# A change to a kernel

A Trainium2 kernel in Tile for eight cores. Each change is traced through the code before it is run; then its result is given, and at the end why.

## The inputs

From the reference program:

~~~python
kernel_name = 'mk_decoder_preln_d1_seqx_r4_133749'
~~~

The reference program's inputs, by name, type and shape, before any split over the cores:

~~~text
x: bfloat16 [8, 256, 512]
ctx_2048: bfloat16 [8, 256, 512]
L0_attn_Wq: bfloat16 [512, 2048]
L0_attn_Wk: bfloat16 [512, 512]
L0_attn_Wv: bfloat16 [512, 512]
L0_attn_Wo: bfloat16 [2048, 512]
L0_attn_bo: bfloat16 [512]
L0_xattn_ssm_kernel: bfloat16 [32, 512]
L0_xattn_D: bfloat16 [32]
L0_ffn_w_gate_up: bfloat16 [4096, 512]
L0_ffn_w_proj: bfloat16 [512, 2048]
~~~

## The kernel

This version passes the check below.

~~~python
import ml_dtypes
import numpy as np
import concourse.bass as bass
import concourse.tile as tile
from concourse import libnrt, mybir
from concourse.kernels.custom_comms.mesh import tile_mesh_allgather_device
F32 = mybir.dt.float32
BF = mybir.dt.bfloat16
I16 = mybir.dt.int16
ALU = mybir.AluOpType
ACTF = mybir.ActivationFunctionType
GROUPS = [list(range(8))]
NTZ = 4
LIMIT = 1e19
def input_shard_spec():
    eight = ("core_a", "core_b", "hbm")
    return {
        "x": (eight, None, None),
        "ctx_2048": (eight, None, None),
        "L0_ffn_w_gate_up": (eight, None),
        "L0_ffn_w_proj": (None, eight),
    }
def _consts():
    bf = ml_dtypes.bfloat16
    d = np.arange(128) % 64
    inv = 1.0 / 10000.0 ** ((d // 2 * 2) / 64.0)
    ang = inv[:, None] * np.arange(256)[None, :]
    cs = np.stack([np.cos(ang), np.cos(ang), np.sin(ang), np.sin(ang)], 1)
    rot = np.zeros((128, 128), np.float32)
    for i in range(64):
        rot[2 * i + 1, 2 * i] = -1.0
        rot[2 * i, 2 * i + 1] = 1.0
    ident = np.eye(128, dtype=np.float32)
    pw_ = np.zeros((128, 128), np.float32)
    for i in range(128):
        pw_[i, i % 64 * 2 + i // 64] = 1.0
    mats = np.concatenate([rot, ident, pw_], 1).astype(bf)
    slope = 2.0 ** (-(np.arange(1, 33) * 8.0 / 32))
    pos = np.arange(256.0)
    def split(v):
        hi = v.astype(np.float32).astype(bf)
        lo = (v - hi.astype(np.float64)).astype(np.float32).astype(bf)
        return hi, lo
    qa = np.zeros((4, 32, 256), bf)
    ka = np.zeros((4, 8, 256), bf)
    sh, sl = split(slope)
    bh, bl = split(-slope[:, None] * pos[None, :])
    qa[0], qa[1] = sh[:, None], sl[:, None]
    qa[2], qa[3] = bh, bl
    ka[0] = ka[1] = pos.astype(bf)[None, :]
    ka[2] = ka[3] = np.ones(256, bf)
    return cs.astype(bf), mats, qa, ka
class Buf:
    def __init__(self, pool, shape, dt, name, tag=None, bufs=1):
        self.args = (pool, shape, dt, name)
        self.tag, self.bufs = (id(pool), tag or name), bufs
        self.users, self.tile = [], None
    def __getitem__(self, k):
        if self.tile is None:
            pool, shape, dt, name = self.args
            self.tile = pool.tile(shape, dt, name=name, tag=self.tag[1], bufs=self.bufs)
        return self.tile[k]
class Order:
    def __init__(self):
        self.ops = []
        self.writers, self.readers = {}, {}
        self.pri = 0
        self.drain = None
    def __call__(self, eng, cost, fn, r=(), w=(), pri=None, lat=0.2):
        deps = set()
        k = len(self.ops)
        for x in r:
            deps.update(self.writers.get(x, ()))
            self.readers.setdefault(x, []).append(k)
        for x in w:
            deps.update(self.writers.get(x, ()))
            deps.update(self.readers.get(x, ()))
        for x in w:
            self.writers[x] = [k]
            self.readers[x] = []
        deps.discard(k)
        bufs = [x for x in dict.fromkeys((*r, *w)) if isinstance(x, Buf)]
        for x in bufs:
            x.users.append(k)
        self.ops.append((eng, cost, fn, deps, bufs, (self.pri if self.drain is None else min(self.pri, self.drain)) if pri is None else pri, lat))
    def order(self):
        n = len(self.ops)
        end, start = [None] * n, [None] * n
        free = {}
        held, left = {}, {}
        for o in self.ops:
            for b in o[4]:
                left[b] = len(b.users)
        todo = sorted(range(n), key=lambda k: (self.ops[k][5], k))
        now, seq = 0.0, []
        freed = {}
        while todo:
            moved, nxt = False, float("inf")
            busy = set()
            for k in todo:
                eng, cost, fn, deps, bufs, pri, lat = self.ops[k]
                if eng in busy:
                    continue
                engs = eng if isinstance(eng, tuple) else (eng,)
                t = free.get(eng, 0.0)
                ok = True
                for d in deps:
                    if end[d] is None:
                        ok = False
                        break
                    e2 = self.ops[d][0]
                    t = max(t, end[d] + (self.ops[d][6] if e2 != eng else (0.0 if eng in ("PE", "DMA") else 0.07)))
                if not ok:
                    continue
                need = [b for b in bufs if left[b] == len(b.users)]
                for b in need:
                    a = held.setdefault(b.tag, [])
                    if len(a) >= b.bufs:
                        o = a[-b.bufs]
                        if left[o]:
                            ok = False
                            break
                        t = max(t, freed[o])
                if not ok:
                    continue
                if t > now + 1e-9:
                    nxt = min(nxt, t)
                    continue
                for b in need:
                    held[b.tag].append(b)
                start[k], end[k] = t, now + cost
                for e in engs:
                    free[e] = max(now, free.get(e, 0.0)) + cost
                for b in bufs:
                    left[b] -= 1
                    if not left[b]:
                        freed[b] = max(end[u] for u in b.users)
                seq.append(k)
                todo.remove(k)
                moved = True
                break
            if not moved:
                assert nxt < float("inf"), ("no operation can start", now, [(k, self.ops[k][0], self.ops[k][5], self.ops[k][4] and self.ops[k][4][-1].args[3]) for k in todo[:12]])
                now = nxt
        self.end = end
        return seq
def kernel(tc: tile.TileContext, ins: dict, outs: list) -> None:
    nc = tc.nc
    cs_np, mats_np, qa_np, ka_np = _consts()
    cs_d = nc.inline_tensor(cs_np, name="c_cs")
    mats_d = nc.inline_tensor(mats_np, name="c_mats")
    qa_d = nc.inline_tensor(qa_np, name="c_qa")
    ka_d = nc.inline_tensor(ka_np, name="c_ka")
    x, ctx = ins["x"], ins["ctx_2048"]
    Wq, Wk, Wv, Wo, bo = (ins["L0_attn_" + n] for n in ("Wq", "Wk", "Wv", "Wo", "bo"))
    ker, Dv = ins["L0_xattn_ssm_kernel"], ins["L0_xattn_D"]
    wgu, wpr = ins["L0_ffn_w_gate_up"], ins["L0_ffn_w_proj"]
    out = outs[0]
    V, S, G, T, Y = nc.vector, nc.scalar, nc.gpsimd, nc.tensor, nc.sync
    kpad_d = nc.dram_tensor("kpad", [32, 640], BF)
    with (
        tc.sbuf_pool(name="st", bufs=1) as P1,
        tc.sbuf_pool(name="tmp", bufs=2) as P2,
        tc.psum_pool(name="ps", bufs=1) as PS,
        tc.manual_schedule(),
    ):
        op = Order()
        def t1(shape, dt, name, tag=None):
            return Buf(P1, shape, dt, name, tag, 1)
        def t2(shape, dt, name, tag=None, bufs=2):
            return Buf(P2, shape, dt, name, tag, bufs)
        def bank(shape, dt, name, tag):
            return Buf(PS, shape, dt, name, tag, {"cx": 2, "ps": 3}.get(tag, 1))
        def pe(n, fn, r, w):
            op("PE", n * 0.52e-3, fn, r, w)
        def load(dst, ap, src, nbytes, key=None, eng=Y, r=()):
            op("DMA", nbytes / 330e3, lambda: eng.dma_start(out=ap(), in_=src()), r, [dst] if key is None else [key, *([dst] if isinstance(dst, Buf) else [])], lat=1.6)
        K1 = 1024
        xs = t1([128, 2, 512], BF, "xs")
        gun = t1([128, 4, 512], BF, "gun", "f2")
        mats = t1([128, 384], BF, "mats")
        wk = t1([128, 4, 512], BF, "wk", "f0")
        wpn = t1([128, 4, 256], BF, "wpn", "h0")
        cs = t1([128, 4, 256], BF, "cs", "h3")
        wq = [t1([128, 4, 512], BF, f"wq{c}", f"w{c}") for c in range(4)]
        qr = t1([68, 32, 256], BF, "qr", "big1")
        kr = t1([68, 8, 256], BF, "kr")
        kp = t1([32, 640], BF, "kp")
        dsb = t1([32, 1], BF, "dsb")
        wv = t1([128, 4, 512], BF, "wv", "f1")
        cxn = t1([128, 2, 512], BF, "cxn", "h1")
        bob = t1([1, 512], BF, "bob")
        wqv = Wq.rearrange("(b p) c -> p b c", p=128)
        def gload(dst, ap, src, key):
            op("POOL", 0.5, lambda: G.dma_start(out=ap(), in_=src()), (), [key], lat=2.5)
        for b in range(2):
            load(xs, (lambda b: lambda: xs[:, b])(b), (lambda b: lambda: x[0, b * 128:(b + 1) * 128])(b), 128 * K1, key=("xs", b))
        XS = [("xs", 0), ("xs", 1)]
        load(mats, lambda: mats[:], lambda: mats_d[:, :], 96 * K1)
        load(wk, lambda: wk[:], lambda: Wk.rearrange("(b p) c -> p b c", p=128), 512 * K1)
        load(gun, lambda: gun[:], lambda: wgu.rearrange("(b p) d -> p b d", p=128), 512 * K1)
        load(cs, lambda: cs[:], lambda: cs_d[:, :, :], 256 * K1)
        def loadq(c):
            load(wq[c], lambda: wq[c][:], lambda: wqv[:, :, c * 512:(c + 1) * 512], 512 * K1)
        loadq(0)
        load(wv, lambda: wv[:], lambda: Wv.rearrange("(b p) c -> p b c", p=128), 512 * K1)
        load(wpn, lambda: wpn[:], lambda: wpr.rearrange("(b p) h -> p b h", p=128), 256 * K1)
        loadq(1)
        load(cxn, lambda: cxn[:], lambda: ctx[0].rearrange("(b p) d -> p b d", p=128), 256 * K1)
        loadq(2)
        loadq(3)
        gload(kp, lambda: kp[:, 128:640], lambda: ker[:, :], kp)
        gload(dsb, lambda: dsb[:], lambda: Dv.rearrange("(p o) -> p o", o=1), dsb)
        gload(qr, lambda: qr[64:68], lambda: qa_d[:, :, :], "qa")
        gload(kr, lambda: kr[64:68], lambda: ka_d[:, :, :], "ka")
        gload(bob, lambda: bob[:], lambda: bo.rearrange("(o c) -> o c", o=1), bob)
        def rot():
            return mats[:, 0:128]
        def idb():
            return mats[:, 128:256]
        def pwt():
            return mats[:, 256:384]
        neg30 = t1([128, 1], F32, "neg30")
        mhalf = t1([128, 1], F32, "mhalf")
        o2048 = t1([128, 1], BF, "o2048")
        v1 = t1([128, 2, 8, 65], BF, "v1")
        ones1 = t1([1, 128], BF, "ones1")
        warm = t1([128, 512], BF, "warm", "h2")
        op("DVE", 0.3, lambda: V.memset(warm[:], 0.0), (), [warm])
        op("DVE", 0.05, lambda: V.memset(neg30[:], -30.0), (), [neg30])
        op("DVE", 0.05, lambda: V.memset(mhalf[:], -0.5), (), [mhalf])
        op("DVE", 0.05, lambda: V.memset(o2048[:], 1.0 / 2048), (), [o2048])
        op("POOL", 0.1, lambda: G.memset(v1[:, :, :, 64:65], 1.0), (), ["v1o"])
        op("POOL", 0.1, lambda: G.memset(ones1[:], 1.0), (), [ones1])
        op("POOL", 0.1, lambda: G.memset(kp[:, 0:128], 0.0), (), ["kpz"])
        pw = bank([128, 512], F32, "pw", "cv")
        def warmup():
            for k in range(13):
                T.matmul(out=pw[:], lhsT=warm[:, 0:128], rhs=warm[:], start=True, stop=True)
        op("PE", 5.2, warmup, [warm], [pw])
        def layernorm(src, dst, rk, wk_, psum=False, flat=None):
            bs = t2([128, 6], F32, "bs")
            mv = t2([128, 2], F32, "mv")
            ve = t2([128, 1], F32, "ve")
            rs = t2([128, 1], F32, "rs")
            op("DVE", 0.6, lambda: V.bn_stats(out=bs[:], in_=(flat or src)()), rk, [bs])
            op("DVE", 0.08, lambda: V.bn_aggr(out=mv[:], in_=bs[:]), [bs], [mv])
            op("DVE", 0.07, lambda: V.tensor_scalar(out=ve[:], in0=mv[:, 1:2], scalar1=1e-5, scalar2=None, op0=ALU.add), [mv], [ve])
            op("POOL", 0.51, lambda: G.tensor_tensor(out=rs[:], in0=ve[:], in1=mhalf[:, 0:1], op=ALU.pow), [ve, mhalf], [rs])
            op("DVE", 0.72 if psum else 0.33, lambda: V.tensor_scalar(out=dst(), in0=src(), scalar1=mv[:, 0:1], scalar2=rs[:], op0=ALU.subtract, op1=ALU.mult), [*rk, mv, rs], wk_)
        op.pri = 0
        xnT = t1([128, 4, 256], BF, "xnT")
        def ln1(b):
            xn = t2([128, 512], BF, "xn")
            layernorm(lambda: xs[:, b], lambda: xn[:], [("xs", b)], [xn])
            pt = bank([128, 4, 128], BF, "pt", "cx")
            def tr():
                for d in range(4):
                    T.transpose(out=pt[:, d], in_=xn[:, d * 128:(d + 1) * 128], identity=idb())
            pe(512, tr, [xn, mats], [pt])
            op("DVE", 0.33, lambda: V.tensor_copy(out=xnT[:, :, b * 128:(b + 1) * 128], in_=pt[:]), [pt], [("xnT", b)])
        ln1(0)
        ln1(1)
        XN = [("xnT", 0), ("xnT", 1)]
        def rope(ps, dst, key, fast=False):
            qb = t2([128, 2, 256], BF, "qb", bufs=3)
            pr = bank([128, 2, 256], F32, "pr", "pr")
            ta = t2([128, 2, 256], BF, "ta", bufs=3)
            tb = t2([128, 2, 256], BF, "tb")
            op.drain = 9
            op("ACT", 0.48, lambda: S.copy(out=qb[:], in_=ps[:]), [ps], [qb])
            pe(512, lambda: T.matmul(out=pr[:], lhsT=rot(), rhs=qb[:], start=True, stop=True), [qb, mats], [pr])
            if fast:
                op("DVE", 0.335, lambda: V.tensor_tensor(out=ta[:], in0=qb[:], in1=cs[:, 0:2], op=ALU.mult), [qb, cs], [ta])
            else:
                op("POOL", 1.11, lambda: G.tensor_tensor(out=ta[:], in0=qb[:], in1=cs[:, 0:2], op=ALU.mult), [qb, cs], [ta])
            op("DVE", 0.6, lambda: V.tensor_tensor(out=tb[:], in0=pr[:], in1=cs[:, 2:4], op=ALU.mult), [pr, cs], [tb])
            op("DVE", 0.335, lambda: V.tensor_tensor(out=dst(0), in0=ta[0:64], in1=tb[0:64], op=ALU.add), [ta, tb], [(key, 0)])
            op("DVE", 0.335, lambda: V.tensor_tensor(out=dst(1), in0=ta[64:128], in1=tb[64:128], op=ALU.add), [ta, tb], [(key, 1)])
            op.drain = None
        def proj(name, lhs, keys, tag="pq"):
            pk = bank([128, 2, 256], F32, name, tag)
            def mm():
                for j in range(2):
                    for d in range(4):
                        T.matmul(out=pk[:, j], lhsT=lhs(j, d), rhs=xnT[:, d], start=(d == 0), stop=(d == 3))
            pe(2048, mm, keys + XN, [pk])
            return pk
        def kproj(half):
            pk = proj("pk", lambda j, d: wk[:, d, (half * 2 + j) * 128:(half * 2 + j + 1) * 128], [wk], ("pq", "cv")[half])
            rope(pk, lambda t: kr[0:64].rearrange("p (b t) s -> p t b s", t=2)[:, t, half * 2:half * 2 + 2], f"kr{half}", True)
        def qproj(g):
            pq = proj("pq", lambda j, d: wq[g // 2][:, d, (g * 2 + j) % 4 * 128:((g * 2 + j) % 4 + 1) * 128], [wq[g // 2]])
            rope(pq, lambda t: qr[0:64].rearrange("p (b t) s -> p t b s", t=2)[:, t, g * 2:g * 2 + 2], f"qr{g}", g < 2)
        def vproj(b):
            pv = bank([128, 8, 64], F32, "pv", "ps")
            def mm():
                for d in range(4):
                    T.matmul(out=pv[:], lhsT=xnT[:, d, b * 128:(b + 1) * 128], rhs=wv[:, d], start=(d == 0), stop=(d == 3))
            pe(2048, mm, [wv, *XN], [pv])
            op("ACT", 0.48, lambda: S.copy(out=v1[:, b, :, 0:64], in_=pv[:]), [pv], [("v1", b)])
        ctxT = t1([128, 16, 2, 128], BF, "ctxT")
        rden = t1([128, 2, 32], F32, "rden")
        def probs(g, sb, tb, s_, pair):
            ps = bank([128, 4, 128], F32, "ps", "ps")
            kk = [(f"kr{g // 4}", 0), (f"kr{g // 4}", 1), (f"qr{g}", 0), (f"qr{g}", 1), "qa", "ka"]
            pe(512, lambda: T.matmul(out=ps[:], lhsT=kr[:, g, tb * 128:(tb + 1) * 128], rhs=qr[:, 4 * g:4 * g + 4, s_], start=True, stop=True), kk, [ps])
            op.drain = 9
            op("ACT", 0.48, lambda: S.activation(out=ps[:], in_=ps[:], func=ACTF.Tanh, scale=1.0 / 240), [ps], [ps])
            op("ACT", 0.57, lambda: S.activation(out=pair[:, tb], in_=ps[:], func=ACTF.Exp, scale=30.0, bias=neg30[:]), [ps, neg30, pair], [("pT", g, sb, tb)])
            if tb == sb:
                op("POOL", 0.58, lambda: G.affine_select(out=pair[:, tb], in_=pair[:, tb], pattern=[[0, 4], [1, 128]], compare_op=ALU.is_ge, fill=0.0, base=0, channel_multiplier=-1), [pair, ("pT", g, sb, tb)], [("pT", g, sb, tb)])
            op.drain = None
            return ("pT", g, sb, tb)
        def attn(g, sb):
            nt = sb + 1
            s_ = slice(sb * 128, sb * 128 + 128)
            pc = bank([128, 4, 65], F32, "pc", "cx")
            cn = t2([128, 256], BF, "cn", bufs=2)
            px = bank([128, 2, 128], BF, "px", "cx")
            pTs = [None] * nt
            pair = t2([128, nt, 4, 128], BF, f"pT{sb}", bufs=2)
            for tb in range(nt - 1, -1, -1):
                pTs[tb] = probs(g, sb, tb, s_, pair)
            op.drain = 9
            def mm():
                for h in range(4):
                    for tb in range(nt):
                        T.matmul(out=pc[:, h], lhsT=pair[:, tb, h], rhs=v1[:, tb, g], start=(tb == 0), stop=(tb == nt - 1))
            pe(80 * 4 * nt, mm, ["v1o", pair, *pTs, *[("v1", b) for b in range(nt)]], [pc])
            rk = ("rd", g, sb)
            op("DVE", 0.1, lambda: V.reciprocal(out=rden[:, sb, 4 * g:4 * g + 4], in_=pc[:, :, 64]), [pc], [rk])
            op("DVE", 0.335, lambda: V.tensor_tensor(
                out=cn[:].rearrange("p (h e) -> p h e", h=4), in0=pc[:, :, 0:64],
                in1=rden[:, sb, 4 * g:4 * g + 4].unsqueeze(2).to_broadcast([128, 4, 64]), op=ALU.mult), [pc, rk], [cn])
            def tr():
                for j in range(2):
                    T.transpose(out=px[:, j], in_=cn[:, j * 128:(j + 1) * 128], identity=idb())
            op.drain = 8
            pe(256, tr, [cn, mats], [px])
            if sb:
                op("DVE", 0.2, lambda: V.tensor_copy(out=ctxT[:, 2 * g:2 * g + 2, sb], in_=px[:]), [px], [("ctxT", g, sb)])
            else:
                op("ACT", 0.26, lambda: S.copy(out=ctxT[:, 2 * g:2 * g + 2, sb], in_=px[:]), [px], [("ctxT", g, sb)])
            op.drain = None
        onesb = t1([128, 1], F32, "onesb")
        op("POOL", 0.1, lambda: G.memset(onesb[:], 1.0), (), [onesb])
        ENG4 = (mybir.EngineType.SP, mybir.EngineType.PE, mybir.EngineType.Activation, mybir.EngineType.DVE, mybir.EngineType.Pool)
        def guard(sb, po, redo):
            big = t2([128, 1], F32, "big")
            bad = t2([128, 1], F32, "bad")
            flag = t1([1, 1], mybir.dt.int32, f"flag{sb}")
            pfl = bank([128, 512], F32, "pfl", "cx")
            RD = [("rd", g, sb) for g in range(8)]
            op("DVE", 0.1, lambda: V.reduce_max(out=big[:], in_=rden[:, sb], axis=mybir.AxisListType.X), RD, [big])
            op("DVE", 0.07, lambda: V.tensor_scalar(out=bad[:], in0=big[:], scalar1=LIMIT, scalar2=None, op0=ALU.is_gt), [big], [bad])
            op("PE", 0.1, lambda: T.matmul(out=pfl[0:1, 0:1], lhsT=bad[:], rhs=onesb[:], start=True, stop=True), [bad, onesb], [pfl])
            op("DVE", 0.07, lambda: V.tensor_copy(out=flag[:], in_=pfl[0:1, 0:1]), [pfl], [flag])
            ps = bank([128, 2, 256], F32, "psg", "ps")
            px = bank([128, 2, 128], BF, "pxg", "cx")
            tt = t2([128, 2, 256], F32, "tt", bufs=1)
            pair = t2([128, 2, 2, 128], BF, "pairg", "tb")
            pncn = t2([128, 384], BF, "pncn", "tb")
            mx = t2([128, 2], F32, "mx", bufs=1)
            qs = slice(sb * 128, sb * 128 + 128)
            n = 128 * (sb + 1)
            def heads(g, k):
                pn, cn = pncn[:, 0:n], pncn[:, 256:384]
                qf, kf, vf, cf = (t[:].rearrange(r) for t, r in ((qr, "p h s -> p (h s)"), (kr, "p g s -> p (g s)"), (v1, "p b g e -> p b (g e)"), (ctxT, "p k b s -> p (k b s)")))
                for h in range(2):
                    T.matmul(out=ps[:, h, 0:n], lhsT=qf[:, bass.ds(g * 1024 + (2 * k + h) * 256 + sb * 128, 128)], rhs=kf[:, bass.ds(g * 256, n)], start=True, stop=True)
                S.activation(out=tt[:, :, 0:n], in_=ps[:, :, 0:n], func=ACTF.Tanh, scale=1.0 / 240)
                G.affine_select(out=tt[:, :, qs], in_=tt[:, :, qs], pattern=[[0, 2], [-1, 128]], compare_op=ALU.is_ge, fill=-1e30, base=0, channel_multiplier=1)
                V.reduce_max(out=mx[:], in_=tt[:, :, 0:n], axis=mybir.AxisListType.X)
                V.tensor_scalar(out=mx[:], in0=mx[:], scalar1=-30.0, scalar2=None, op0=ALU.mult)
                for h in range(2):
                    S.activation(out=pn, in_=tt[:, h, 0:n], func=ACTF.Exp, scale=30.0, bias=mx[:, h:h + 1])
                    for tb in range(sb + 1):
                        T.transpose(out=px[:, tb], in_=pn[:, tb * 128:(tb + 1) * 128], identity=idb())
                    V.tensor_copy(out=pair[:, 0:sb + 1, h], in_=px[:, 0:sb + 1])
                pc = ps[:].rearrange("p a b -> p (a b)")[:, 0:130].rearrange("p (h e) -> p h e", h=2)
                for h in range(2):
                    for tb in range(sb + 1):
                        T.matmul(out=pc[:, h], lhsT=pair[:, tb, h], rhs=vf[:, tb, bass.ds(g * 65, 65)], start=(tb == 0), stop=(tb == sb))
                V.reciprocal(out=mx[:], in_=pc[:, :, 64])
                V.tensor_tensor(out=cn.rearrange("p (h e) -> p h e", h=2), in0=pc[:, :, 0:64], in1=mx[:].unsqueeze(2).to_broadcast([128, 2, 64]), op=ALU.mult)
                T.transpose(out=px[:, 0], in_=cn, identity=idb())
                V.tensor_copy(out=cf[:, bass.ds(g * 512 + k * 256 + sb * 128, 128)], in_=px[:, 0])
            def f():
                v = nc.values_load(flag[0:1, 0:1], engines=ENG4, skip_runtime_bounds_check_because="only compared with 0")
                with tc.If(v > 0, preferred_fallthrough_block=False):
                    with tc.For_i(0, 8) as g:
                        heads(g, 0)
                        heads(g, 1)
                    for k in redo:
                        k()
            op(("PE", "ACT", "DVE", "POOL"), 0.8, f, [flag, ps, px, tt, pair, pncn, mx, po, qr, kr, v1, ctxT, mats, *wo], [po])
        mine = t1([128, 3072], BF, "mine")
        qz = t1([128, 2, 24, 64, 2], BF, "qz")
        wsc = t1([128, 2, 48], BF, "wsc")
        def quant_in(src, rk, k0, abs_):
            def f(i, func):
                return lambda: S.activation(out=qz[:, i, k0:k0 + 4].rearrange("p k e g -> p k g e"), in_=src().rearrange("p (k g e) -> p k g e", g=2, e=64), func=func)
            if abs_:
                op("ACT", 0.52, f(0, ACTF.Abs), [rk], [("mk", k0)])
            else:
                op("ACT", 0.52, f(1, ACTF.Sign), [rk], [("sg", k0)])
        def quant_sum(k0, n):
            pa = bank([128, 48], F32, "pabs", "cv")
            def mm():
                for e in range(64):
                    T.matmul(out=pa[:, 0:2 * n], lhsT=idb(), rhs=qz[:, 0, k0:k0 + n, e], start=(e == 0), stop=(e == 63))
            op("PE", 2.0, mm, [mats, *[("mk", k) for k in range(k0, k0 + n, 4)]], [pa])
            c_ = slice(2 * k0, 2 * k0 + 2 * n)
            op("DVE", 0.08, lambda: V.tensor_scalar(out=wsc[:, 0, c_], in0=pa[:, 0:2 * n], scalar1=1.0 / 64, scalar2=1e-8, op0=ALU.mult, op1=ALU.max), [pa], [("wsc", k0)])
            op("DVE", 0.08, lambda: V.tensor_scalar(out=wsc[:, 1, c_], in0=wsc[:, 0, c_], scalar1=0.5, scalar2=None, op0=ALU.mult), [("wsc", k0)], [("wsh", k0)])
        def quant_blocks(k0, sk):
            def sc_(i):
                return wsc[:, i, 2 * k0:2 * k0 + 8].rearrange("p (k o g) -> p k o g", o=1, g=2).to_broadcast([128, 4, 64, 2])
            def tt(o, i0, i1, alu):
                return lambda: V.tensor_tensor(out=qz[:, o, k0:k0 + 4], in0=qz[:, i0, k0:k0 + 4], in1=i1(), op=alu)
            op("DVE", 0.335, tt(0, 0, lambda: sc_(1), ALU.is_gt), [("mk", k0), ("wsh", sk)], [("mk", k0)])
            op("DVE", 0.335, tt(1, 1, lambda: sc_(0), ALU.mult), [("sg", k0), ("wsc", sk)], [("sg", k0)])
            op("DVE", 0.335, tt(1, 1, lambda: qz[:, 0, k0:k0 + 4], ALU.mult), [("mk", k0), ("sg", k0)], [("sg", k0)])
        def quant_t(off, nk, k0, ident, key):
            for k in range(nk):
                qt(off, nk, k0, ident, key, k)
        def qt(off, nk, k0, ident, key, k):
            px = bank([128, 4, 128], BF, "pxq", "cv")
            def tr():
                for b in range(4):
                    T.transpose(out=px[:, b], in_=qz[:, 1, k0 + b * nk + k].rearrange("p e g -> p (e g)"), identity=ident())
            pe(512, tr, [mats, *[("sg", q) for q in range(k0, k0 + 4 * nk, 4)]], [px])
            dst = lambda: mine[:, off + k * 512:off + (k + 1) * 512].rearrange("p (b r) -> p b r", b=4)
            if k % 2:
                op("ACT", 0.48, lambda: S.copy(out=dst(), in_=px[:]), [px], [(key, k)])
            else:
                op("DVE", 0.33, lambda: V.tensor_copy(out=dst(), in_=px[:]), [px], [(key, k)])
        every = t1([128, 8, 3072], BF, "every")
        def gather(lo, hi, rk, key):
            op("DMA", (hi - lo) * 11.65 / 2048, lambda: tile_mesh_allgather_device(tc, every[:, :, lo:hi], mine[:, lo:hi], "R p f -> S p R f", replica_groups=GROUPS), rk, [key], lat=1.5)
        cT = t1([128, 4, 16, 32], BF, "cT")
        kv = t1([128, 4, 36, 32], BF, "kv")
        Wc = t1([128, 4, 32, 36], BF, "Wc")
        tzs = {}
        def kpad():
            op("DVE", 0.1, lambda: V.tensor_tensor(out=kp[:, 128:129], in0=kp[:, 128:129], in1=dsb[:], op=ALU.add), [kp, dsb], [kp])
            op("DMA", 0.15, lambda: Y.dma_start(out=kpad_d[:, :], in_=kp[:]), [kp, "kpz"], ["kpad"], lat=2.0)
        def tload(c):
            tz = tzs[c] = t2([128, 4, 512], BF, "tz", bufs=NTZ)
            load(tz, lambda: tz[:], lambda: bass.AP(kpad_d, c * 4 * 640 + 1, [[1, 128], [640, 4], [1, 512]]), 512 * K1, r=["kpad"])
        def convprep(b):
            px = bank([128, 4, 128], BF, "pxc", "cx")
            cxr = t2([128, 4, 128], BF, "cxr", "xn")
            def rev():
                src = cxn[:, b]
                G.tensor_copy(out=cxr[:], in_=bass.AP(src.tensor, src.offset + 127, [list(src.ap[0]), [128, 4], [-1, 128]]))
            def tr():
                for d in range(4):
                    T.transpose(out=px[:, d], in_=cxr[:, d], identity=idb())
            op("POOL", 0.55, rev, [cxn], [cxr])
            pe(512, tr, [cxr, mats], [px])
            pxv = lambda: px[:].rearrange("p d (h i) -> p d i h", i=8)
            op("DVE", 0.6, lambda: V.tensor_copy(out=cT[:, :, 0:8, b * 16:(b + 1) * 16], in_=pxv()), [px], [("cT", b)])
            op("ACT", 0.48, lambda: S.copy(out=cT[:, :, 8:16, b * 16:(b + 1) * 16], in_=pxv()), [px], [("cU", b)])
        CT = [("cT", 0), ("cT", 1), ("cU", 0), ("cU", 1)]
        def kvprod(dl, e, parts):
            n = 4 // parts
            for k in range(parts):
                kvp(dl, e, k * n, (k + 1) * n)
        def kvp(dl, e, a, b):
            eng = V if e == "DVE" else G
            m = 4 if dl == 4 else 8
            op(e, (b - a) * m / 8 * (0.155 if e == "DVE" else 0.55), lambda: eng.tensor_tensor(out=kv[:, a:b, dl * 8:dl * 8 + m], in0=cT[:, a:b, 0:m], in1=cT[:, a:b, dl:dl + m], op=ALU.mult), CT, [("kv", dl, a)])
        def conv(c):
            for h2 in range(2):
                conv2(c, h2)
        def conv2(c, h2):
            tz = tzs[c]
            pcv = bank([128, 2, 4, 36], F32, "pcv", "cv")
            h0 = c * 4 + h2 * 2
            def mm():
                for h in range(2):
                    for lag in range(4):
                        T.matmul(out=pcv[:, h, lag:4], lhsT=tz[:, h2 * 2 + h, lag * 128:(lag + 1) * 128], rhs=kv[:, 0:4 - lag, :, h0 + h], start=(lag == 0), stop=(lag == 3))
            kvk = [k for k in op.writers if isinstance(k, tuple) and k[0] == "kv"]
            pe(720, mm, [tz, *kvk], [pcv])
            op.drain = 9
            op("DVE", 0.37, lambda: V.tensor_copy(out=Wc[:, :, h0:h0 + 2].rearrange("p b h e -> p h b e"), in_=pcv[:]), [pcv], [("Wc", h0)])
            op.drain = None
        wov = Wo.rearrange("(b p) c -> p b c", p=128)
        wo = []
        def wload(c):
            w = t1([128, 4, 512], BF, f"wo{c}", f"w{c}")
            load(w, lambda: w[:], lambda: wov[:, c * 4:(c + 1) * 4], 512 * K1)
            wo.append(w)
        x2s, xfT = [], []
        PRODS = [(0, 0), (1, 1), (1, 0), (2, 1), (2, 0), (3, 1), (3, 0), (4, 1)]
        def tail(sb):
            po = bank([128, 512], F32, "po", ("pq", "pr")[sb])
            def init():
                T.matmul(out=po[:], lhsT=ones1[:], rhs=bob[:], start=True, stop=False)
                T.matmul(out=po[:], lhsT=idb(), rhs=xs[:, sb], start=False, stop=False)
            pe(1024, init, [ones1, bob, mats, xs, *XS, *([("qr7", 0), ("qr7", 1), ("ctxT", 0, 1)] if sb else [("qr7", 0), ("qr7", 1), ("ctxT", 0, 0)])], [po])
            def omm(g):
                def f():
                    for blk in (2 * g, 2 * g + 1):
                        T.matmul(out=po[:], lhsT=ctxT[:, blk, sb], rhs=wo[blk // 4][:, blk % 4], start=False, stop=(blk == 15))
                return f
            for g in range(8):
                pe(1024, omm(g), [("ctxT", g, sb), wo[g // 2]], [po])
            guard(sb, po, [init, *[omm(g) for g in range(8)]])
            xn = t2([128, 512], BF, "xn")
            layernorm(lambda: po[:], lambda: xn[:], [po], [xn], True)
            pt = bank([128, 4, 128], BF, "ptq", "cx")
            def tr():
                for d in range(4):
                    T.transpose(out=pt[:, d], in_=xn[:, d * 128:(d + 1) * 128], identity=idb())
            pe(512, tr, [xn, mats], [pt])
            qn = t1([128, 4, 16, 16], BF, f"qn_{sb}")
            ptv = lambda: pt[:].rearrange("p d (h i) -> p d h i", i=8)
            op("DVE", 0.33, lambda: V.tensor_copy(out=qn[:, :, :, 0:8], in_=ptv()), [pt], [("qn", sb, 0)])
            op("ACT", 0.48, lambda: S.copy(out=qn[:, :, :, 8:16], in_=ptv()), [pt], [("qn", sb, 1)])
            for k in range(8):
                prod(sb, k, po, qn)
            xf = t2([128, 512], BF, "xf", "xn")
            layernorm(lambda: po[:].rearrange("p (k g e) -> p k g e", g=2, e=64), lambda: xf[:].rearrange("p (k e g) -> p k g e", g=2, e=64), [po], [xf], True, lambda: po[:])
            pf = bank([128, 4, 128], BF, "ptf", "cx")
            def tr2():
                for d in range(4):
                    T.transpose(out=pf[:, d], in_=xf[:, d * 128:(d + 1) * 128], identity=idb())
            pe(512, tr2, [xf, mats], [pf])
            xT = t1([128, 4, 128], BF, f"xT_{sb}")
            op("ACT", 0.48, lambda: S.copy(out=xT[:], in_=pf[:]), [pf], [xT])
            x2 = t1([128, 512], F32, f"x2_{sb}", f"h{2 * sb + 1}")
            op("ACT", 0.48, lambda: S.copy(out=x2[:], in_=po[:]), [po], [x2])
            x2s.append(x2)
            xfT.append(xT)
        def prod(sb, k, po, qn):
            dl, fwd = PRODS[k]
            hs_ = slice(sb * 16, sb * 16 + 16)
            M = t2([128, 4, 16, 8], BF, "M", "ta", bufs=3)
            c0 = dl * 8
            def mul(o0, o1, ci, qi):
                V.tensor_tensor(out=M[:, :, :, o0:o1], in0=Wc[:, :, hs_, c0 + ci:c0 + ci + o1 - o0], in1=qn[:, :, :, qi:qi + o1 - o0], op=ALU.mult)
            def f():
                if dl == 4:
                    mul(0, 4, 0, 4)
                    mul(4, 8, 0, 8)
                elif dl == 0 or fwd:
                    mul(0, 8, 0, dl)
                else:
                    mul(dl, 8, 0, 0)
                    mul(0, dl, 8 - dl, 8 - dl)
            def acc():
                for lb in range(4):
                    T.matmul(out=po[:, lb * 128:(lb + 1) * 128], lhsT=M[:, lb].rearrange("p h j -> p (h j)"), rhs=idb(), start=False, stop=(k == 7 and lb == 3), skip_group_check=True)
            op("DVE", 0.34 if dl == 0 or fwd and dl < 4 else 0.41, f, [("qn", sb, 0), ("qn", sb, 1), *[("Wc", h) for h in range(sb * 16, sb * 16 + 16, 2)]], [M])
            pe(512, acc, [M, mats], [po])
        osb = t1([128, 2, 512], BF, "osb")
        def eg(r, d, c):
            return every[:, r, d * 512 + c * 128:d * 512 + (c + 1) * 128]
        def ffn(sb):
            hT = t1([128, 16, 128], BF, f"hT_{sb}", f"f{2 * sb}")
            hq = t1([128, 16, 128], BF, f"hq_{sb}", "f1")
            pf = [bank([128, 256], F32, f"pf{ch}", (("pq", "cv"), ("pq", "pr"))[sb][ch]) for ch in range(2)]
            for q in range(4):
                ffn_in(sb, q, hT, hq)
            def down(q, ch):
                def f():
                    for j in range(4 * q, 4 * q + 4):
                        o = 2048 + j % 2 * 512 + ch * 256
                        T.matmul(out=pf[ch][:], lhsT=hT[:, j], rhs=every[:, j // 2, o:o + 256], start=(j == 0), stop=(j == 15))
                return f
            pss = bank([128, 1], F32, "pss", "cx")
            def ssq(q):
                def f():
                    for j in range(4 * q, 4 * q + 4):
                        T.matmul(out=pss[:], lhsT=hq[:, j], rhs=o2048[:], start=(j == 0), stop=(j == 15))
                return f
            for q in range(4):
                pe(1024, down(q, 0), [("hT", sb, q), hT, "AG2"], [pf[0]])
            for q in range(4):
                op("PE", 0.13, ssq(q), [("hq", sb, q), o2048, hq], [pss])
            for q in range(4):
                pe(1024, down(q, 1), [("hT", sb, q), hT, "AG2"], [pf[1]])
            e1 = t2([128, 1], F32, "e1")
            iv = t2([128, 1], F32, "iv")
            op("DVE", 0.07, lambda: V.tensor_scalar(out=e1[:], in0=pss[:], scalar1=float(np.finfo(np.float32).eps), scalar2=1.0 if sb else 4.0, op0=ALU.add, op1=ALU.mult), [pss], [e1])
            op("POOL", 0.51, lambda: G.tensor_tensor(out=iv[:], in0=e1[:], in1=mhalf[:, 0:1], op=ALU.pow), [e1, mhalf], [iv])
            def fin(ch):
                c_ = slice(ch * 256, ch * 256 + 256)
                op("DVE", 0.36, lambda: V.scalar_tensor_tensor(out=osb[:, sb, c_], in0=pf[ch][:], scalar=iv[:], in1=x2s[sb][:, c_], op0=ALU.mult, op1=ALU.add), [pf[ch], iv, x2s[sb]], [("osb", sb, ch)])
            fin(0)
            fin(1)
        def ffn_in(sb, q, hT, hq):
            pg = [bank([128, 4, 128], F32, f"pg{half}", "ps") for half in range(2)]
            sg_ = t2([128, 4, 128], BF, "sg_", "qb", bufs=3)
            def mm(half):
                def f():
                    for c in range(4):
                        for d in range(4):
                            T.matmul(out=pg[half][:, c], lhsT=eg(half * 4 + q, d, c), rhs=xfT[sb][:, d], start=(d == 0), stop=(d == 3))
                return f
            pe(2048, mm(0), [xfT[sb], "AG1"], [pg[0]])
            pe(2048, mm(1), [xfT[sb], "AG1"], [pg[1]])
            h_ = lambda: hT[:, 4 * q:4 * q + 4]
            if sb:
                op("ACT", 0.48, lambda: S.activation(out=sg_[:], in_=pg[0][:], func=ACTF.Silu), [pg[0]], [sg_])
            else:
                op("ACT", 0.48, lambda: S.activation(out=sg_[:], in_=pg[0][:], func=ACTF.Tanh, scale=0.5), [pg[0]], [sg_])
                op("DVE", 0.62, lambda: V.scalar_tensor_tensor(out=sg_[:], in0=sg_[:], scalar=1.0, in1=pg[0][:], op0=ALU.add, op1=ALU.mult), [sg_, pg[0]], [sg_])
            op("DVE", 0.6, lambda: V.tensor_tensor(out=h_(), in0=sg_[:], in1=pg[1][:], op=ALU.mult), [sg_, pg[1], hT], [("hT", sb, q)])
            op("ACT", 0.52, lambda: S.activation(out=hq[:, 4 * q:4 * q + 4], in_=h_(), func=ACTF.Square, scale=1.0 if sb else 0.5), [("hT", sb, q), hT, hq], [("hq", sb, q)])
        op.pri = 1
        kproj(0)
        kproj(1)
        op.pri = 2
        vproj(0)
        for g in range(8):
            op.pri = 10 + g
            qproj(g)
            attn(g, 0)
            if g == 1:
                vproj(1)
        op.pri = 11.5
        gsrc = [(lambda b: lambda: gun[:, b])(b) for b in range(4)]
        wsrc = [(lambda b: lambda: wpn[:, 2 * b:2 * b + 2].rearrange("p b h -> p (b h)"))(b) for b in range(2)]
        for b in range(4):
            quant_in(gsrc[b], gun, 4 * b, True)
        for b in range(2):
            quant_in(wsrc[b], wpn, 16 + 4 * b, True)
        quant_sum(0, 24)
        for b in range(4):
            quant_in(gsrc[b], gun, 4 * b, False)
        for k0 in range(0, 16, 4):
            quant_blocks(k0, 0)
        quant_t(0, 4, 0, pwt, "mg")
        op.pri = -1
        kpad()
        op.pri = 4
        for c in range(4):
            tload(c)
        op.pri = 12.5
        convprep(0)
        convprep(1)
        op.pri = 13.5
        kvprod(0, "DVE", 2)
        kvprod(3, "POOL", 4)
        kvprod(1, "DVE", 2)
        kvprod(2, "DVE", 2)
        kvprod(4, "POOL", 4)
        op.pri = 15.5
        for b in range(2):
            quant_in(wsrc[b], wpn, 16 + 4 * b, False)
        quant_blocks(16, 0)
        quant_blocks(20, 0)
        quant_t(2048, 2, 16, idb, "mw")
        op.pri = 5
        for c in range(4):
            wload(c)
        op.pri = 6
        gather(0, 2048, [("mg", k) for k in range(4)], "AG1")
        op.pri = 14.5
        for c in range(4):
            conv(c)
        op.pri = 5.5
        for c in range(4, 8):
            tload(c)
        op.pri = 18
        gather(2048, 3072, [("mw", k) for k in range(2)], "AG2")
        for g in range(8):
            op.pri = 20 + g
            attn(g, 1)
        for c in range(4, 8):
            op.pri = 24.5
            conv(c)
        op.pri = 21.5
        tail(0)
        op.pri = 30
        tail(1)
        op.pri = 40
        ffn(0)
        n0 = len(op.ops)
        op.pri = 41
        ffn(1)
        seq = op.order()
        cuts = [next(k for k in range(len(op.ops)) if key in op.writers and k in op.writers[key]) for key in (("osb", 0, 1), ("osb", 1, 0), ("osb", 1, 1))]
        pieces = [(0, 0, 512), (1, 0, 256), (1, 256, 512)]
        todo = list(seq)
        def emit(upto):
            while True:
                k = todo.pop(0)
                op.ops[k][2]()
                if k == upto:
                    break
        emit(cuts[0])
        allo = P1.tile([128, 8, 2, 512], BF, name="allo", tag="big1")
        outv = out.rearrange("r (b p) d -> b p r d", b=2)
        with tc.collective(replica_groups=GROUPS, shared_outs=[allo[:]], sems=3) as cc:
            for i, (sb, lo, hi) in enumerate(pieces):
                if i:
                    emit(cuts[i])
                for arm in tc.SwitchCoreId([mybir.EngineType.Pool, mybir.EngineType.SP], n=256):
                    rank = arm.logical % 8
                    base = arm.logical - rank
                    phys = [libnrt.logical_to_physical_core_id(base + r, arm.node_id_4, trn_type="TRN2") for r in range(8)]
                    masks = [libnrt.get_dma_mask_from_physical(phys[r], phys[0]) for r in range(8)]
                    if rank == 0:
                        if i == 0:
                            cc.wait_entry_barrier(synchronizes=[allo[:]])
                        G.tensor_copy(out=allo[:, 0, sb, lo:hi], in_=osb[:, sb, lo:hi])
                        cc.wait_inc(cc.sems[i], sum(bin(m).count("1") for m in masks[1:]), acquire=[allo[:, :, sb, lo:hi]])
                        Y.dma_start(out=outv[sb, :, :, lo:hi], in_=allo[:, :, sb, lo:hi])
                    else:
                        pa = libnrt.PhysicalAddress.from_phys(phys[0], node_id=arm.node_id_4)
                        cc.remote_dma(allo[:, rank, sb, lo:hi], osb[:, sb, lo:hi], remote_sem=cc.sems[i], pid=pa.pnc, routing_id=pa.rid, dma_engine_mask=masks[rank])
        assert not todo
~~~

## The check

Each version is built for the chip and then run in the instruction-level simulator with its race detector on. The run must end, and the outputs must be finite and agree with the reference within bounds. A version can fail by a data race, a semaphore race, a deadlock, NaN or inf, wrong values, a read of memory that it has not written, or a refusal by the build. The simulator fills memory that was never written with NaN and refuses most reads of bytes that still belong to an earlier tile. Tile gives a tile its slot at its first write; tiles of one tag take their slots in the order in which the code first writes them, while other ready work may be reordered; a deadlock over slots is found when the kernel is built.

## Change 1, to the kernel above

~~~diff
--- before.py
+++ after.py
@@ -1,3 +1,4 @@
+from bisect import insort
 import ml_dtypes
 import numpy as np
 import concourse.bass as bass
@@ -10,6 +11,180 @@
 ALU = mybir.AluOpType
 ACTF = mybir.ActivationFunctionType
 GROUPS = [list(range(8))]
+PRI = {
+    '-1|DMA|kp': 16.695,
+    '-1|DVE|dsb': 16.711,
+    '0|DMA|cs': 16.48,
+    '0|DMA|cxn': 19.755,
+    '0|DMA|gun': 12.799,
+    '0|DMA|mats': 14.185,
+    '0|DMA|wk': 17.023,
+    '0|DMA|wpn': 17.786,
+    '0|DMA|wq0': 17.786,
+    '0|DMA|wq1': 20.674,
+    '0|DMA|wq2': 22.933,
+    '0|DMA|wq3': 28.5,
+    '0|DMA|wv': 17.786,
+    '0|DMA|xs': 4.394,
+    '0|DVE|bs': 1.399,
+    '0|DVE|mhalf': 30.231,
+    '0|DVE|mv': 18.821,
+    '0|DVE|neg30': 20.584,
+    '0|DVE|o2048': 37.576,
+    '0|DVE|pt': 12.735,
+    '0|DVE|ve': 25.108,
+    '0|DVE|warm': 19.471,
+    '0|DVE|xn': 10.451,
+    '0|PE|pt': 17.442,
+    '0|PE|pw': 30.93,
+    '0|POOL|?': 31.082,
+    '0|POOL|bob': 32.304,
+    '0|POOL|dsb': 22.818,
+    '0|POOL|kp': 30.911,
+    '0|POOL|ones1': 7.989,
+    '0|POOL|onesb': 9.653,
+    '0|POOL|rs': 47.71,
+    '10|PE|pq': -2.218,
+    '10|PE|ps': -1.662,
+    '11.5|ACT|gun': 27.12,
+    '11.5|ACT|pxq': 36.564,
+    '11.5|ACT|wpn': 15.059,
+    '11.5|DVE|?': 18.704,
+    '11.5|DVE|pabs': -3.036,
+    '11.5|DVE|pxq': 17.554,
+    '11.5|PE|pabs': 10.561,
+    '11.5|PE|pxq': 7.725,
+    '11|ACT|pv': 29.534,
+    '11|PE|pq': 2.033,
+    '11|PE|ps': 15.254,
+    '11|PE|pv': 17.577,
+    '12.5|ACT|pxc': 25.405,
+    '12.5|DVE|pxc': 27.035,
+    '12.5|PE|pxc': 18.81,
+    '12.5|POOL|cxr': 31.092,
+    '12|PE|pq': 14.962,
+    '12|PE|ps': 23.12,
+    '13.5|DVE|?': 25.649,
+    '13.5|POOL|?': 17.879,
+    '13|PE|pq': 28.495,
+    '13|PE|ps': 8.884,
+    '14.5|PE|pcv': 2.164,
+    '14|PE|pq': 51.357,
+    '14|PE|ps': 25.717,
+    '15.5|ACT|pxq': 26.979,
+    '15.5|ACT|wpn': 26.872,
+    '15.5|DVE|?': 32.901,
+    '15.5|DVE|pxq': -12.425,
+    '15.5|PE|pxq': 9.777,
+    '15|PE|pq': 43.823,
+    '15|PE|ps': 24.721,
+    '16|PE|pq': 19.253,
+    '16|PE|ps': -13.286,
+    '17|PE|pq': 44.849,
+    '17|PE|ps': 6.168,
+    '18|DMA|?': 20.55,
+    '1|ACT|qb': -1.197,
+    '1|DVE|ta': 40.541,
+    '1|DVE|tb': 21.101,
+    '1|PE|pk': 26.047,
+    '1|PE|pr': -13.182,
+    '20|PE|ps': 25.428,
+    '21.5|ACT|ptq': 27.487,
+    '21.5|ACT|x2_0': 27.507,
+    '21.5|ACT|xT_0': 5.986,
+    '21.5|ALL|wo3': 17.325,
+    '21.5|DVE|M': 24.291,
+    '21.5|DVE|bad': 5.735,
+    '21.5|DVE|big': 7.838,
+    '21.5|DVE|bs': 23.693,
+    '21.5|DVE|flag0': 39.446,
+    '21.5|DVE|mv': -4.916,
+    '21.5|DVE|ptq': 9.511,
+    '21.5|DVE|ve': -8.91,
+    '21.5|DVE|xf': 3.971,
+    '21.5|DVE|xn': 14.95,
+    '21.5|PE|pfl': -0.922,
+    '21.5|PE|po': 19.095,
+    '21.5|PE|ptf': 16.795,
+    '21.5|PE|ptq': 14.096,
+    '21.5|POOL|rs': 31.735,
+    '21|PE|ps': 27.299,
+    '22|PE|ps': 31.637,
+    '23|PE|ps': 31.843,
+    '24.5|PE|pcv': 35.311,
+    '24|PE|ps': 32.459,
+    '25|PE|ps': 41.96,
+    '26|PE|ps': 30.84,
+    '27|PE|ps': 39.129,
+    '2|ACT|pv': 10.727,
+    '2|PE|pv': 0.403,
+    '30|ACT|ptq': 14.25,
+    '30|ACT|x2_1': 35.526,
+    '30|ACT|xT_1': 24.563,
+    '30|ALL|wo3': 24.595,
+    '30|DVE|M': 22.717,
+    '30|DVE|bad': 12.639,
+    '30|DVE|big': 3.605,
+    '30|DVE|bs': 30.608,
+    '30|DVE|flag1': 16.104,
+    '30|DVE|mv': 26.519,
+    '30|DVE|ptq': 37.966,
+    '30|DVE|ve': 15.716,
+    '30|DVE|xf': 35.446,
+    '30|DVE|xn': 42.385,
+    '30|PE|pfl': 26.392,
+    '30|PE|po': 44.667,
+    '30|PE|ptf': 37.091,
+    '30|PE|ptq': 38.114,
+    '30|POOL|rs': 26.787,
+    '40|ACT|hq_0': 6.974,
+    '40|ACT|sg_': -30.049,
+    '40|DVE|e1': 43.657,
+    '40|DVE|hT_0': 23.297,
+    '40|DVE|pg0': 44.336,
+    '40|DVE|x2_0': 26.826,
+    '40|PE|pf0': 49.494,
+    '40|PE|pf1': 47.736,
+    '40|PE|pg0': 41.552,
+    '40|PE|pg1': 46.805,
+    '40|PE|pss': -8.555,
+    '40|POOL|iv': 17.724,
+    '41|ACT|hq_1': 18.389,
+    '41|ACT|sg_': 7.7,
+    '41|DVE|e1': 40.418,
+    '41|DVE|hT_1': -7.47,
+    '41|DVE|x2_1': -0.14,
+    '41|PE|pf0': 5.38,
+    '41|PE|pf1': 28.792,
+    '41|PE|pg0': -25.381,
+    '41|PE|pg1': -7.068,
+    '41|PE|pss': -28.517,
+    '41|POOL|iv': 15.685,
+    '4|DMA|tz': 36.746,
+    '5.5|DMA|tz': 43.577,
+    '5|DMA|wo0': 43.206,
+    '5|DMA|wo1': 33.242,
+    '5|DMA|wo2': 55.855,
+    '5|DMA|wo3': 41.652,
+    '6|DMA|?': 25.943,
+    '8|ACT|px': 0.646,
+    '8|DVE|px': 23.102,
+    '8|PE|px': -11.104,
+    '9|ACT|pT0': -1.749,
+    '9|ACT|pT1': 2.291,
+    '9|ACT|ps': 37.116,
+    '9|ACT|qb': -16.234,
+    '9|DVE|cn': -4.666,
+    '9|DVE|pc': 8.918,
+    '9|DVE|pcv': 17.299,
+    '9|DVE|ta': 36.626,
+    '9|DVE|tb': 16.501,
+    '9|PE|pc': 1.929,
+    '9|PE|pr': 3.521,
+    '9|POOL|pT0': 5.417,
+    '9|POOL|pT1': -0.434,
+    '9|POOL|ta': -1.159,
+}
 NTZ = 4
 LIMIT = 1e19
 def input_shard_spec():
@@ -82,39 +257,36 @@
         bufs = [x for x in dict.fromkeys((*r, *w)) if isinstance(x, Buf)]
         for x in bufs:
             x.users.append(k)
-        self.ops.append((eng, cost, fn, deps, bufs, (self.pri if self.drain is None else min(self.pri, self.drain)) if pri is None else pri, lat))
+        if pri is None:
+            pri = self.pri if self.drain is None else min(self.pri, self.drain)
+        key = "%g|%s|%s" % (pri, eng if isinstance(eng, str) else "ALL", bufs[-1].args[3] if bufs else "?")
+        self.ops.append((eng, cost, fn, deps, bufs, PRI.get(key, pri), lat))
     def order(self):
         n = len(self.ops)
         end, start = [None] * n, [None] * n
-        free = {}
+        free, freed = {}, {}
         held, left = {}, {}
-        for o in self.ops:
+        after = [[] for _ in range(n)]
+        wait = [len(o[3]) for o in self.ops]
+        for k, o in enumerate(self.ops):
+            for d in o[3]:
+                after[d].append(k)
             for b in o[4]:
                 left[b] = len(b.users)
-        todo = sorted(range(n), key=lambda k: (self.ops[k][5], k))
+        early = [0.0] * n
+        ready = sorted((self.ops[k][5], k) for k in range(n) if not wait[k])
         now, seq = 0.0, []
-        freed = {}
-        while todo:
-            moved, nxt = False, float("inf")
-            busy = set()
-            for k in todo:
+        while len(seq) < n:
+            pick, nxt = None, float("inf")
+            for item in ready:
+                k = item[1]
                 eng, cost, fn, deps, bufs, pri, lat = self.ops[k]
-                if eng in busy:
-                    continue
                 engs = eng if isinstance(eng, tuple) else (eng,)
-                t = free.get(eng, 0.0)
+                t = max(early[k], free.get(eng, 0.0))
                 ok = True
-                for d in deps:
-                    if end[d] is None:
-                        ok = False
-                        break
-                    e2 = self.ops[d][0]
-                    t = max(t, end[d] + (self.ops[d][6] if e2 != eng else (0.0 if eng in ("PE", "DMA") else 0.07)))
-                if not ok:
-                    continue
                 need = [b for b in bufs if left[b] == len(b.users)]
                 for b in need:
-                    a = held.setdefault(b.tag, [])
+                    a = held.get(b.tag, ())
                     if len(a) >= b.bufs:
                         o = a[-b.bufs]
                         if left[o]:
@@ -126,22 +298,29 @@
                 if t > now + 1e-9:
                     nxt = min(nxt, t)
                     continue
-                for b in need:
-                    held[b.tag].append(b)
-                start[k], end[k] = t, now + cost
-                for e in engs:
-                    free[e] = max(now, free.get(e, 0.0)) + cost
-                for b in bufs:
-                    left[b] -= 1
-                    if not left[b]:
-                        freed[b] = max(end[u] for u in b.users)
-                seq.append(k)
-                todo.remove(k)
-                moved = True
+                pick = item
                 break
-            if not moved:
-                assert nxt < float("inf"), ("no operation can start", now, [(k, self.ops[k][0], self.ops[k][5], self.ops[k][4] and self.ops[k][4][-1].args[3]) for k in todo[:12]])
+            if pick is None:
+                assert nxt < float("inf"), ("no operation can start", now, [(k, self.ops[k][0], p) for p, k in ready[:12]])
                 now = nxt
+                continue
+            ready.remove(pick)
+            for b in need:
+                held.setdefault(b.tag, []).append(b)
+            start[k], end[k] = now, now + cost
+            for e in engs:
+                free[e] = max(now, free.get(e, 0.0)) + cost
+            for b in bufs:
+                left[b] -= 1
+                if not left[b]:
+                    freed[b] = max(end[u] for u in b.users)
+            seq.append(k)
+            for d in after[k]:
+                e2 = self.ops[d][0]
+                early[d] = max(early[d], end[k] + (lat if e2 != eng else (0.0 if eng in ("PE", "DMA") else 0.07)))
+                wait[d] -= 1
+                if not wait[d]:
+                    insort(ready, (self.ops[d][5], d))
         self.end = end
         return seq
 def kernel(tc: tile.TileContext, ins: dict, outs: list) -> None:
@@ -394,7 +573,7 @@
                         heads(g, 1)
                     for k in redo:
                         k()
-            op(("PE", "ACT", "DVE", "POOL"), 0.8, f, [flag, ps, px, tt, pair, pncn, mx, po, qr, kr, v1, ctxT, mats, *wo], [po])
+            op(("PE", "ACT", "DVE", "POOL"), 1.0, f, [flag, ps, px, tt, pair, pncn, mx, po, qr, kr, v1, ctxT, mats, *wo], [po])
         mine = t1([128, 3072], BF, "mine")
         qz = t1([128, 2, 24, 64, 2], BF, "qz")
         wsc = t1([128, 2, 48], BF, "wsc")
@@ -700,7 +879,7 @@
         with tc.collective(replica_groups=GROUPS, shared_outs=[allo[:]], sems=3) as cc:
             for i, (sb, lo, hi) in enumerate(pieces):
                 if i:
-                    emit(cuts[i])
+                    emit(cuts[i] if i < 2 else seq[-1])
                 for arm in tc.SwitchCoreId([mybir.EngineType.Pool, mybir.EngineType.SP], n=256):
                     rank = arm.logical % 8
                     base = arm.logical - rank
~~~

### Trace

1. The diff, in order.
   - It adds the `insort` import and the `PRI` table, which is keyed by old priority, engine and last buffer name.
   - `__call__` takes `PRI.get(key, pri)` as the priority. The dependency sets stay as they were.
   - `order()` is rewritten around `ready`, `wait`, `after` and `early`.
   - The modelled cost of `guard` goes from 0.8 to 1.0.
   - The third `emit` runs to `seq[-1]` instead of `cuts[2]`.
   - No shape, tag, bank, semaphore or operand changes. Only the order in which operations are written to Tile can move.

2. Key building. `bufs[-1].args[3]` exists whenever `bufs` is non-empty, and `"?"` covers the rest, such as the gathers and the `V.tensor_tensor` blocks in `quant_blocks`. For `guard` the list ends in `*wo` and `po` is already earlier in it, so `dict.fromkeys` leaves `wo3` last and the key is `21.5|ALL|wo3`, which is in the table. A key that is missing falls back to the old number, so no lookup fails.

3. The new `order()`. `wait[k] = len(deps)`, and each dependency decrements it once through `after`, since `deps` is a set. An operation enters `ready` only when all its producers have been appended to `seq`, so every recorded dependency is kept. `early[d]` repeats the old lag formula: `lat` across engines, 0 on PE and DMA, 0.07 elsewhere. The `busy` set was never filled in the old code, so its removal alters nothing. `start[k]` becomes `now`, and nothing shown reads it. Each pass of the loop either picks an operation or advances `now`.

4. Is `len(a) >= b.bufs` with `a[-b.bufs]` enough when one operation needs two tiles of one tag? `guard` needs `pairg` and `pncn`, both with tag `tb` and two slots, and both look at the same `a[-2]`, so `a[-1]` goes unchecked. The other users of `tb` are the rope tiles. `init` reads `("qr7", 0)` and `("qr7", 1)`, and each `("ctxT", g, sb)` descends from both halves of `qr{g}` and the needed `kr`. So every rope add precedes `guard(0)`, and all rope `tb` tiles are finished by then. For the guard that comes second, `a[-2]` and `a[-1]` both belong to the other guard and end with the same operation. That closes it.

5. Are true dependencies absent from the recorded keys, which the old priorities might have hidden?
   - `v1`: its ones column has key `"v1o"` and its data has `("v1", b)`; the `pc` matmul lists both.
   - `kp`: the store lists `kp` and `"kpz"`, and `tload` lists `"kpad"`.
   - `kv`: `kvk` is gathered after all `kvprod` calls.
   - `Wc`: `prod` lists all eight `h0` keys of its half.
   - `guard(0)` reads `qr`, `kr` and block 0 of `v1`; all of these were written before the `ctxT` entries that `omm` needs.
   - Products into `po` come after the layernorm reads through `readers[po]`.
   - Reuse of `h1`, `h3`, `f0`, `f1`, `f2` and `w0`–`w3` is gated by `left[o]`.
   No read before its writer is found.

6. Can the slots lock in the FFN? `pg0` at 41.552 is ahead of `pg1` at 46.805, with three `ps` slots. In block 0, `pg0` is released by the `scalar_tensor_tensor` on `sg_` without `pg1`. Three `sg_` tiles can be held, and the fourth `pg0` then occupies one `ps` slot, which leaves two for `pg1`. In block 1 the Silu frees `pg0` the same way. A blocked state would also stop at `assert nxt < float("inf")`. Four `pg0` against three slots and three `sg_` closes.

7. The cuts, block 1. `41|PE|pf0` is 5.38 and `pf1` is 28.792, so `fin(0)` is ready no later than `fin(1)`; on a tie the lower `k` wins. Hence `cuts[1]` precedes `cuts[2]`. Nearly every operation leads to a `fin`; the exception, the warm-up, is ready at once on an idle PE. If `("osb", 1, 1)` is last, `seq[-1]` equals `cuts[2]`, and `assert not todo` holds in any case.

8. The cuts, block 0. `40|PE|pf0` is 49.494 and `pf1` is 47.736, so the second half is preferred. Piece 0 reads `osb[:, 0, 0:512]` right after `emit(cuts[0])`, where `cuts[0]` is `fin(1)`. Could `fin(0)` come later and columns 0–255 be read unwritten? Both also wait for `iv`. From the last `hT` the path to `iv` is about 0.2 + 0.52 + 0.2 + 0.13 + 0.2 + 0.07 + 0.2 + 0.51 + 0.2, some 2.2 µs plus queueing. The two last `down` operations need about 0.2 + 0.53 + 0.53 + 0.2, some 1.5 µs. With AG2 in time, both banks are ready before `iv`, both `fin` share priority 26.826, and the lower `k`, `fin(0)`, goes first. A long PE diversion or a late AG2 would break this; block 1's PE work at -25.381 could be such a diversion, but it needs all of `tail(1)` first.

9. `allo` takes the slot of `qr` (`big1`) outside `Order`, so `guard(1)` must be emitted before `cuts[0]`. Its `omm` sits at 44.667, ahead of the `down` operations at 47–49. A tuple engine has no `free` entry, so `guard` starts once its dependencies and slots allow. Block 0's FFN has about 13 µs of PE work after all of `tail(0)`, so `guard(1)` is expected first, though this rests on simulated times that cannot be fully replayed here.

10. PSUM and races. Tile orders accesses from the emitted order, and no bank or explicit semaphore use changes. The collective's three semaphores and its waits are untouched.

11. Weighing. The riskiest access is the copy of `osb[:, 0, 0:512]` after `fin(1)`, which a late `pf0` would turn into a read of unwritten bytes. The wait on `iv` in both `fin` calls and the tie on `k` make the good order likely. Second is `allo` ahead of `guard(1)`, which would be a deadlock. Neither is shown to occur, so a pass is the forecast, with real doubt about the schedule.

Verdict before the run: it passes the check (chance of passing: 66 in 100).

### Result

The version read memory that it had not written, or went out of bounds.

~~~text
concourse.bass_interp.WorkerFailure: Worker process crashed during simulation: 8 (exit code 1)
Worker 8 raised RuntimeError: Attempt to read data for sbuf tensor osb_1767 (id: 190) accessed memory that's partially uninitialized
~~~

## Trying a fix

Steps 8 and 11 name this fault: worker 8 finds `osb_1767` partially uninitialized because `cuts[0]` ignores `("osb", 0, 0)`, which the new `PRI` numbers likely put later. Piece 0 needs the later writer in `seq`; `emit` must also accept a cut already passed.

~~~diff
--- before.py
+++ after.py
@@ -865,13 +865,10 @@
         ffn(1)
         seq = op.order()
-        cuts = [next(k for k in range(len(op.ops)) if key in op.writers and k in op.writers[key]) for key in (("osb", 0, 1), ("osb", 1, 0), ("osb", 1, 1))]
+        cuts = [max((k for key in keys for k in op.writers[key]), key=seq.index) for keys in ([("osb", 0, 0), ("osb", 0, 1)], [("osb", 1, 0)], [("osb", 1, 1)])]
         pieces = [(0, 0, 512), (1, 0, 256), (1, 256, 512)]
         todo = list(seq)
         def emit(upto):
-            while True:
-                k = todo.pop(0)
-                op.ops[k][2]()
-                if k == upto:
-                    break
+            while upto in todo:
+                op.ops[todo.pop(0)][2]()
         emit(cuts[0])
         allo = P1.tile([128, 8, 2, 512], BF, name="allo", tag="big1")
~~~

Piece 0 now follows both writers of `osb[:, 0]`, piece 1 follows its own writer, and piece 2 follows everything, so each copy or send reads written columns. A later first cut only helps `guard(1)` precede `allo`. The remaining risk is a second fault of the reordered schedule, such as a slot deadlock or wrong values, but the kernel was built and ran as far as the final sends, which makes that less likely. Chance of passing: 88 in 100.

The patched version passed the check.

The run confirms the cut after both writers of block 0. The looser `emit` was not tested alone, and the patched version was not run on a chip. The patch cures the order. Piece 0 stays one 512-column piece, as it was before change 1. The `'40|PE|pf0'` entry of `PRI` is another place, but a weaker one: the cut would still rest on modelled times.

## Why change 1 failed

A piece may be sent only after every writer of its columns stands in the program; the rule comes from the message, the cause from the code. Before the change, equal priorities within block 0 and the lower index put `fin(0)` first, so one cut could stand for two writers. A chip would be harmed: the send precedes the write in the program, so nothing holds it for those bytes.

The trace in hindsight. Step 8 asked exactly the right question and closed it wrongly. It assumed that both `down` chains finish about 1.5 µs after the last `hT`, inside the 2.2 µs path to `iv`, and set aside block 1's PE work because that needs `tail(1)` first. Yet step 9 itself noted that block 1's `omm`, at 44.667, beats the `down` operations at 47 to 49. The other PE keys of `tail(1)` (26.392, 37.091, 38.114) beat them too, and then block 1's FFN at -25.381, -7.068, -28.517, 5.38 and 28.792. Block 0's `pf0` chain therefore ranks last on PE whenever such work is ready. Step 11 kept the hazard only as a doubt.

Step 7 did not check whether `cuts[1]` could precede `cuts[0]`, which would exhaust `todo`. It also took 5.38 before 28.792 as proof that block 1's `fin(0)` is ready first. That leaves out the banks: block 1's `pf0` must wait if block 0's `pf0` holds `pq`, while its `pf1` uses `pr`.

Step 6 counted the `pg0` tiles of one block only. Block 1's `pg0`, at -25.381, outranks block 0's `pg1`, at 46.805, and competes for the same three `ps` slots and three `sg_` slots, so its count does not rule out a lock. That `order()` ended without its assertion shows that none arose in the model.

The second suspicion, `allo` ahead of `guard(1)`, is answered by the first run: a deadlock over slots is found when the kernel is built, and the failing version was built and reached the simulator. In the patched version `allo` comes no earlier in `seq`.

To carry over. When a change to priorities can reorder operations, check every hard-coded cut that stands for several writers: here one half's writer released a read of both halves.
